# A change to a kernel

A Trainium2 kernel in raw Bass. Each change is traced through the code before it is run; then its result is given, and at the end why.

## The inputs

From the reference program:

~~~python
kernel_name = 'mk_decoder_postln_d2_seqx_r4_39d455'
~~~

The reference program's inputs, by name, type and shape:

~~~text
x: float32 [8, 256, 256]
ctx_768: float32 [8, 77, 192]
L0_attn_W_in: float32 [1024, 256]
L0_attn_conv_w: float32 [512, 4]
L0_attn_conv_b: float32 [512]
L0_attn_W_xproj: float32 [544, 512]
L0_attn_D: float32 [512]
L0_attn_W_out: float32 [256, 512]
L0_xattn_Wq: float32 [256, 1024]
L0_xattn_Wk: float32 [192, 1024]
L0_xattn_Wv: float32 [192, 1024]
L0_xattn_Wo: float32 [1024, 256]
L0_xattn_bo: float32 [256]
L0_ffn_w12: float32 [8, 512, 256]
L0_ffn_w3: float32 [8, 256, 256]
L0_ffn_shared_w1: float32 [1024, 256]
L0_ffn_shared_w2: float32 [1024, 256]
L0_ffn_shared_w3: float32 [256, 1024]
L0_ffn_router_w: float32 [8, 256]
L0_ffn_expert_bias: float32 [8]
L1_attn_w_qkv: float32 [768, 256]
L1_attn_w_out: float32 [256, 256]
L1_attn_b_out: float32 [256]
L1_xattn_Wq: float32 [256, 1024]
L1_xattn_Wk: float32 [192, 1024]
L1_xattn_Wv: float32 [192, 1024]
L1_xattn_Wo: float32 [1024, 256]
L1_xattn_bo: float32 [256]
L1_ffn_g_info: float32 [12, 2, 256]
L1_ffn_W_qkv: float32 [256, 768]
L1_ffn_W_proj: float32 [256, 256]
L1_ffn_b_proj: float32 [256]
~~~

## The kernel

This version passes the check below. Parts that the changes do not touch are left out, as marked.

~~~python
from contextlib import ExitStack
from itertools import chain
import numpy as np
import concourse.bass as bass
from concourse import mybir
F32 = mybir.dt.float32
F32R = mybir.dt.float32r
BF16 = mybir.dt.bfloat16
F16 = mybir.dt.float16
LIFT = float(10 * np.log(2.0))
ALU = mybir.AluOpType
ACT = mybir.ActivationFunctionType
AX = mybir.AxisListType
RMAX = bass.bass_isa.ReduceOp.max
P = 128
B, S, D, CK, CD = 8, 256, 256, 77, 192
# ... lines 17 to 21 left out
A = slice(None)
# ... lines 23 to 35 left out
    at, out = 0, {}
# ... lines 37 to 42 left out
P1, N1 = places(LAY1)
P1F, N1F = places(LAY1F)
PR, NR = places(LAYR)
PC, NC_ = places(LAYC)
# ... lines 47 to 50 left out
    def at(self, *step):
        return self.sem, self.value[step]
    def up(self, *step):
        self.n += 1
        assert self.value[step] == self.n, (step, self.n)
        return self.sem
# ... lines 57 to 62 left out
def pair_of(t, pl, name, c):
    return part(t[0], pl, name, c), part(t[1], pl, name, c)
def cols(t, *idx):
    return tuple(v[idx] for v in t)
def mm3(pe, o, l, r, start, stop):
    pe.matmul(o, l[0], r[0], start=start, stop=False)
    pe.matmul(o, l[0], r[1], start=False, stop=False)
    return pe.matmul(o, l[1], r[0], start=False, stop=stop)
def pause(n):
    for _ in range(n):
        yield
def beside(gens):
    gens = list(gens)
    while gens:
        for g in list(gens):
            try:
                next(g)
                yield
            except StopIteration:
                gens.remove(g)
def together(gens):
    for _ in beside(gens):
        pass
def program(nc, x_in, ctx_in, w0_in, w0f_in, wu_in, wr_in, w1_in, w1f_in, const_in, out, keep):
    es = ExitStack()
    with es:
        def sb(name, n, dt=F32, scope=es):
            return scope.enter_context(nc.sbuf_tensor(name, [P, n], dt))
        def sem(name):
            return es.enter_context(nc.semaphore(name))
# ... lines 93 to 105 left out
        vm, vmi, mhalf, lift = (part(cst, PC, n) for n in ("vm", "vmi", "half", "lift"))
        streams = []
        for i in range(2):
# ... lines 109 to 111 left out
            st.ps = es.enter_context(nc.psum_tensor(f"ps{i}", [P, 2048], F32))
# ... lines 113 to 115 left out
        def work(scope, phase, nf, nr):
            for st in streams:
                st.m[phase] = sb(f"m{phase}{st.i}", nf, F32, scope)
                st.r[phase] = sb(f"r{phase}{st.i}", nr, F32R, scope)
        def bank(st, i, n=512):
            return st.ps[:, 512 * i:512 * i + n]
        def pair(st, i):
            return st.ps[:, 1024 * i:1024 * (i + 1)]
# ... lines 124 to 130 left out
        w1, w1_raw = weights("w1", N1, phw)
        w1f = sb("w1f", N1F, F32, phw)
        ph2 = ExitStack()
        work(ph2, 2, 1024, 2048)
        xTall = tuple(sb(f"xTall{i}", 4096, F32R, ph2)[:, :].rearrange("p (k n) -> p k n", k=2) for i in range(2))
        gates = sb("gates", 128, F32, ph2)
        raw = sb("raw", 2 * UW, F32, ph2)
        uw = [tuple(sb(f"uw{i}{j}", UW, F32R, ph2) for j in range(2)) for i in range(2)]
        wr = sb("wr", NR, F32, ph2)
# ... lines 140 to 146 stand in the diff
        work(ph4, 4, 13168, 8432)
        onesr_t = sb("onesr", P, F32R, ph4)
        onesr = onesr_t[:, :]
        for st in streams:
            st.diag = sb(f"diag{st.i}", 128, F32R, ph4)
        ph4.close()
        d_cst, d_ctx, d_w0f, d_kv, d_wr, d_w1f, d_w1, d_wp, d_out = (
            sem(f"d_{n}") for n in ("cst", "ctx", "w0f", "kv", "wr", "w1f", "w1", "wp", "out"))
# ... lines 155 to 159 left out
        LN = ["add", "bs0", "bs1", "ba", "ln"]
# ... lines 161 to 174 left out
        G4 = range(4)
        XPE = ["v0", "v1", "k0", "k1", "xT", "q0", "q1", "s0", "s1", "s2", "s3", "t0", "t1", "o0", "t2", "o1", "t3", "o2", "o3", "y"]
        XACT = ["v0", "v1", "k0", "k1", "xT", "q0", "q1", "e0", "e1", "e2", "e3", "t0", "t1", "o0", "t2", "o1", "t3", "o2", "o3"]
        XDVE = ["xT", "m0", "u0", "m1", "u1", "n0", "r0", "m2", "u2", "n1", "r1", "m3", "u3", "n2", "r2", "n3", "r3", "o0", "o1", "o2", "o3", *LN]
        def xpool(L, b):
# ... lines 180 to 188 stand in the diff
            return [s for k in range(max(map(len, rows))) for r in rows if k < len(r) for s in r[k]]
        def a_rounds(i):
            pe = [[f"mx{i}{j}{g}"] for j, g in JG] + [[f"tr{i}"]] + [[]] * i
            ac = [[]] * 4 + [[f"Tr{i}"]] + [[]] * i
            dv = [[f"nm{i}{j}{g}"] for j, g in JG] + [[]] + [[]] * i
            for g in G4:
                pe += [[f"s{i}{g}"], [], [f"o{i}{g}"]]
# ... lines 196 to 205 stand in the diff
        M_PE = [[[f"mx{i}{j}{g}"] for j, g in JG] + [[f"tr{i}"]] for i in range(2)]
        M_ACT = [[[]] * 4 + [[f"Tr{i}"]] for i in range(2)]
        M_DVE = [[[f"nm{i}{j}{g}"] for j, g in JG] for i in range(2)]
        W_R = [tuple(r[5 + i:] for r in a_rounds(i)) for i in range(2)]
# ... lines 210 to 248 left out
        for st in streams:
            i, bs = st.i, st.batches
            st.l0_pe = Signal(sem(f"l0_pe{i}"), steps(["xT", "xb", "z", "proj", "bc", "y"], bs))
            st.l0_act = Signal(sem(f"l0_act{i}"), steps(["xT", "xb", "z", "xc", "xr", "B", "abs", "exp", "ln", "y"], bs))
            st.l0_dve = Signal(sem(f"l0_dve{i}"), steps(["z0", "xT", *CONV, "xr", "Bc", "g", "sp", "dl", "yf", "y", *LN], bs))
# ... lines 254 to 260 left out
            st.moe_pe = Signal(sem(f"moe_pe{i}"), [(b, "xT") for b in bs] + moe_pe())
            st.gate_pe = Signal(sem(f"gate_pe{i}"), [(b, "sc") for b in bs])
            st.moe_act = Signal(sem(f"moe_act{i}"), [(b, "xT") for b in bs] + [(*t, s) for t in MOE for s in ("silu", "hi")])
# ... lines 264 to 268 left out
            st.a_pe = Signal(sem(f"a_pe{i}"), steps(A1PE, bs))
            st.a_act = Signal(sem(f"a_act{i}"), steps(A1ACT, bs))
            st.a_dve = Signal(sem(f"a_dve{i}"), steps(A1DVE, bs))
            st.a_pool = Signal(sem(f"a_pool{i}"), steps(["z0", "z", "bias", "ve", "rs"], bs))
            st.q_pe = Signal(sem(f"q_pe{i}"), steps(["xT", "qkv"], bs))
            st.q_act = Signal(sem(f"q_act{i}"), steps(["xT", "c0", "c1", "c2"], bs))
            st.q_dve = Signal(sem(f"q_dve{i}"), steps(["xT", "sq", "qg", "dq", "gq", "sc", "sim"], bs))
            st.q_pool = Signal(sem(f"q_pool{i}"), steps(["bias", "pow"], bs))
            st.f_pe = Signal(sem(f"f_pe{i}"), ffn_steps("pe", bs))
            st.f_act = Signal(sem(f"f_act{i}"), [("bd0",), *ffn_steps("act", bs)])
# ... lines 279 to 285 stand in the diff
        def c4(v):
            return v.rearrange("p (c n) -> p c n", c=4)
        def l0_views(st):
            v = Stream()
# ... lines 290 to 292 left out
            v.xr = tuple(c4(r[:, 1024 * i:1024 * (i + 1)]) for i in (0, 1))
            v.yr = tuple(c4(r[:, 1024 * i:1024 * (i + 1)]) for i in (2, 3))
            v.win, v.wxp, v.wout = pair_of(w0, P0, "win", 2), pair_of(w0, P0, "wxp", 4), pair_of(w0, P0, "wout", 4)
            v.cv = part(w0f, P0F, "conv", 4)
            return v
        def x_views(st, L):
            v = Stream()
            phase = 3 if L else 1
            m, r = st.m[phase], st.r[phase]
            v.V = m[0:CK, 0:1024]
            v.Kf = m[:, 1024:2256]
            v.K = v.Kf.rearrange("p (c n) -> p c n", c=8)
# ... lines 305 to 312 stand in the diff
            v.wq, v.wo, v.bo = pair_of(w, pl, "wq", 2), pair_of(w, pl, "wo", 8), part(wf, plf, "bo")
            wkv = part(wf, plf, "wkv", 3)
# ... lines 315 to 336 stand in the diff
            m, r, n = st.m[4], st.r[4], b // 2 % 2
            v.qp = m[:, 0:2048].rearrange("p (j h n) -> p j h n", j=2, h=16)
            v.kp = m[:, 2048:4096].rearrange("p (j h n) -> p j h n", j=2, h=16)
            v.vas = [m[:, a:a + 816].bitcast(BF16).rearrange("p (k h i n) -> p k h i n", k=2, h=16, i=3) for a in (4096, 4912)]
            v.va = v.vas[n]
            v.qx = m[0:32, 5728:6752].rearrange("p (h n) -> p h n", h=16)
            v.rawf = m[:, 6752:8288]
            v.raw = k2(v.rawf)
            px = ctxT[:, 512 * st.i:512 * st.i + 512]
            v.pxf, v.pxh, v.pxl = px[:, 0:256], px[:, 256:384].bitcast(F16), px[:, 384:512].bitcast(F16)
# ... lines 347 to 360 left out
        def half_of(st, v, i):
            h = Stream()
            h.i, h.va, h.o = i, v.va[:, :, 8 * i:8 * i + 8, :, :], v.o[:, :, 128 * i:128 * i + 128]
            h.qp, h.kp = (w[:, :, 8 * i:8 * i + 8, :] for w in (v.qp, v.kp))
            h.qT, h.kT = (w[:, 4 * i:4 * i + 4, :] for w in (v.qT, v.kT))
            h.pf, h.ph, h.pl = v.p[i]
            h.s3 = st.sm[:, 64 + 80 * i:132 + 80 * i].rearrange("p (j a n) -> p j a n", j=2, a=2)
            h.rc = st.sm[:, 224 + 4 * i:228 + 4 * i].rearrange("p (j a) -> p j a", j=2)
            return h
# ... lines 370 to 374 left out
        wao, wfq, wfp = pair_of(w1, P1, "wqkv", 2), pair_of(w1, P1, "fqkv", 2), pair_of(wp, {"p": (0, 512)}, "p", 2)
        def ln_room(st, room=None):
# ... lines 377 to 453 left out
        def _(pe):
            def tp(o, i, n=128):
                return pe.transpose(o, i, ident[0:n, 0:n])
# ... lines 457 to 462 left out
            def l0(st, b):
# ... lines 464 to 469 left out
                xT = xT_of(st, 1)
# ... lines 471 to 504 left out
            def xattn(st, b, L):
                v, sig, act_, dve_ = x_views(st, L), st.x_pe[L], st.x_act[L], st.x_dve[L]
                mix_dve = st.a_dve if L else st.l0_dve
                xT = xT_of(st, 3 if L else 1)
# ... lines 509 to 561 left out
                def weigh_values(g):
                    for hh in range(4):
                        h = 4 * g + hh
                        r = 64 * (hh % 2)
                        m = pe.matmul(bank(st, 2 + g % 2)[r:r + 64, 256 * (hh // 2):256 * (hh // 2) + 256], v.V[:, 64 * h:64 * h + 64], v.PT[g % 2][:, 256 * hh:256 * hh + 256], start=True, stop=True)
                    m.then_inc(sig.up(b, f"o{g}"), 1)
# ... lines 568 to 664 left out
            def qkv(st, b, w, sig, dve_):
                xT = xT_of(st, 3)
# ... lines 667 to 674 left out
            def turn(st, hv, s, step):
                i = hv.i
                for c in range(4):
                    for j in range(2):
                        m = tp(pair(st, i)[:, c * 256 + j * 128:c * 256 + (j + 1) * 128], s[:, j, 2 * c:2 * c + 2, :].rearrange("p h n -> p (h n)"))
                m.then_inc(step, 1)
            def maxima(st, b, hv, K, sig, act_, dve_, ready, also=()):
                i, qT, kT = hv.i, hv.qT, hv.kT
# ... lines 683 to 699 left out
            def weigh(st, b, hv, K, sig, act_, dve_, vok, front=None, guard=None):
                i, qT, kT = hv.i, hv.qT, hv.kT
# ... lines 702 to 704 left out
                for g in G4:
                    if g:
                        pe.wait_ge(*dve_.at(b, f"s3{i}{g - 1}"))
                        if g == 1 and front is not None:
                            pe.wait_ge(*act_.at(front, f"Tk{i}"))
                        if g == 2 and front is not None:
                            pe.wait_ge(*act_.at(front, f"Tq{i}"))
# ... lines 712 to 723 left out
                    if front is not None and g < 2:
                        pe.wait_ge(*act_.at(front, f"{('Tk', 'Tq')[g]}{i}"))
# ... lines 726 to 737 left out
            def project(st, b, v, w, sig, dve_):
                for c in range(2):
                    for j in range(2):
                        m = tp(bank(st, 0)[:, c * 256 + j * 128:c * 256 + (j + 1) * 128], v.o[:, j, c * 128:(c + 1) * 128])
                m.then_inc(sig.up(b, "oT"), 1)
                yield
                pe.wait_ge(*dve_.at(b, "oT"))
                for j in range(2):
                    for c in range(2):
# ... lines 747 to 752 stand in the diff
                if b >= 2:
# ... lines 754 to 780 stand in the diff
                turn_x(st, b, st.q_pe)
                qkv(st, b, wfq, st.q_pe, st.q_dve)
                yield
                yield
            def second(st):
                for b in st.batches:
# ... lines 787 to 793 stand in the diff
                v, sig, act_, dve_ = f_views(st, b), st.f_pe, st.f_act, st.f_dve
                hs = [half_of(st, v, i) for i in range(2)]
                yield
                pe.wait_ge(*dve_.at(b, "xq"))
                for i in range(2):
# ... lines 799 to 802 left out
                    turn(st, hs[i], hs[i].kp, sig.up(b, f"tk{i}"))
                    yield
                for i in range(2):
                    if b >= 2:
                        pe.wait_ge(*act_.at(b - 2, f"e{i}1"))
                    else:
                        pe.wait_ge(*act_.at(b, f"Tk{i}"))
# ... lines 810 to 851 left out
            def fa(st, b):
# ... lines 853 to 858 left out
                hs = [half_of(st, v, i) for i in range(2)]
# ... lines 860 to 876 left out
        def _(act):
            def copy(o, i):
                return act.activation(o, i, ACT.Copy)
# ... lines 880 to 1002 left out
            def weights1():
# ... lines 1004 to 1011 left out
                copy(wp[0][:, :], wp_raw[:, :]).then_inc(w1s["hi"].up("wp"), 1)
                yield
            def gating(st):
                for n, b in enumerate(st.batches):
# ... lines 1016 to 1018 left out
                    act.activation(st.sm[:, 32:48], bank(st, 1)[:, 0:16], ACT.Tanh, scale=0.5).then_inc(st.gate_act.up(b, "th"), 1)
# ... lines 1020 to 1023 left out
            def stack(q, qp, kp, sig, b):
                for j in range(2):
                    qh = qp[:, j, :, 0:32].rearrange("p h (a n) -> p h a n", a=2).bitcast(F32R)
                    copy(qh, q[:, j, 0:16, :].unsqueeze(2).to_broadcast([P, 16, 2, 16]))
                    kh = kp[:, j, :, 0:64].rearrange("p h (a n) -> p h a n", a=2)[:, :, :, 0:16].bitcast(F32R)
                    copy(kh, q[:, j, 16:32, :].unsqueeze(2).to_broadcast([P, 16, 2, 16])).then_inc(sig.up(b, f"st{j}"), 1)
            def turned(st, b, i, d, sig, pe_, step):
                act.wait_ge(*pe_.at(b, "t" + step[1:]))
                copy(d.rearrange("p c n -> p (c n)"), pair(st, i)).then_inc(sig.up(b, step), 1)
            def maxima(st, b, hv, sig, pe_):
                yield from pause(4)
                turned(st, b, hv.i, hv.qT, sig, pe_, f"Tr{hv.i}")
                yield
            def weigh(st, b, hv, scale, sig, pe_, dve_, before=None):
                i = hv.i
                yield from pause(i)
                for g in G4:
                    act.wait_ge(*pe_.at(b, f"s{i}{g}"))
                    if g:
                        act.wait_ge(*pe_.at(b, f"o{i}{g - 1}"))
                    elif before is not None:
                        act.wait_ge(*pe_.at(before, f"o{i}3"))
                    act.activation(hv.ph.rearrange("p (a n) -> p a n", a=2), pair(st, i).rearrange("p (a n) -> p a n", a=2), ACT.Exp, scale=scale, bias=lift)
                    act.activation(hv.pf, pair(st, i).rearrange("p (a n) -> p a n", a=2), ACT.Exp, scale=scale, bias=lift).then_inc(sig.up(b, f"e{i}{g}"), 1)
                    yield from pause(3)
            def project(st, b, v, sig, pe_):
                act.wait_ge(*pe_.at(b, "oT"))
# ... lines 1051 to 1056 stand in the diff
                    act.wait_ge(*st.q_dve.at(b - 2, "sim"))
                    act.wait_ge(d_kp[st.i], 16 * (b // 2))
# ... lines 1059 to 1080 stand in the diff
                act.wait_ge(*st.x_dve[1].at(b, "ln"))
                turned_x(st, b, xT_of(st, 3)[0], pe_, sig)
                qkv = k2(st.m[3][:, 1024:2560])
                act.wait_ge(*pe_.at(b, "qkv"))
                for j in range(2):
                    copy(qkv[:, j, 0:512], bank(st, 2 + j)).then_inc(sig.up(b, f"c{j}"), 1)
                copy(qkv[:, :, 512:768], k2(bank(st, 1))).then_inc(sig.up(b, "c2"), 1)
                yield
                yield
            def second(st):
                for b in st.batches:
# ... lines 1092 to 1098 stand in the diff
                act.activation(bdf[:, 0:128], ident, ACT.Copy, scale=0.0)
                act.activation(bdf[:, 128:240], ident[:, 0:112], ACT.Copy, scale=0.0).then_inc(st.f_act.up("bd0"), 1)
            copy(onesr, ones).then_inc(onesr_ok.up("onesr"), 1)
            def front(st, b):
                v, sig, pe_, dve_ = f_views(st, b), st.f_act, st.f_pe, st.f_dve
                hs = [half_of(st, v, i) for i in range(2)]
# ... lines 1105 to 1116 left out
                act.wait_ge(*dve_.at(b, "tl"))
                copy(v.va[:, :, :, 0, 0:16], vraw).then_inc(sig.up(b, "vh"), 1)
                act.wait_ge(*dve_.at(b, "vr"))
                copy(v.va[:, :, :, 1, 0:16], vraw).then_inc(sig.up(b, "vm"), 1)
# ... lines 1121 to 1123 left out
            def register_maxima(st, b, v):
# ... lines 1125 to 1129 left out
                src = bank(st, 0)[:, 0:256].rearrange("p (c n) -> p c n", c=8)
                copy(v.bd[0:64, :, 0:8], src[0:64, :, 0:8])
                copy(v.bd[64:128, :, 8:16], src[64:128, :, 0:8]).then_inc(sig.up(b, "bd"), 1)
                yield from pause(4)
            def registers(st, b, v):
# ... lines 1135 to 1139 left out
                act.activation(v.pxf, bank(st, 0)[:, 0:256], ACT.Exp, scale=0.25, bias=lift).then_inc(sig.up(b, "re"), 1)
                yield
                yield
            def fa(st, b):
# ... lines 1144 to 1147 left out
                hs = [half_of(st, v, i) for i in range(2)]
# ... lines 1149 to 1161 left out
        def _(dve):
            def tt(o, a, b_, op):
                return dve.tensor_tensor(o, a, b_, op)
# ... lines 1165 to 1170 left out
            def reduce(o, i, op, **kw):
                return dve.tensor_reduce(o, i, AX.X, op, **kw)
# ... lines 1173 to 1175 left out
            def layernorm(st, b, sig, pool_, ps=None, room=None):
                xb = xb_of(b)
                s6, mv, rs = ln_room(st, room)
                if ps is not None:
                    tt(xb, ps, xb, ALU.add).then_inc(sig.up(b, "add"), 1)
                    dve.wait_ge(*sig.at(b, "add"))
                for j in range(2):
                    dve.bn_stats(s6[:, j, :], xb[:, j, :]).then_inc(sig.up(b, f"bs{j}"), 1)
                for j in range(2):
                    dve.wait_ge(*sig.at(b, f"bs{j}"))
                    g = dve.bn_aggr(mv[:, j, :], s6[:, j, :])
                g.then_inc(sig.up(b, "ba"), 1)
                yield
                dve.wait_ge(*pool_.at(b, "rs"))
                for j in range(2):
                    n = ts(xb[:, j, :], xb[:, j, :], mv[:, j, 0:1], rs[:, j:j + 1], ALU.subtract, ALU.mult)
                n.then_inc(sig.up(b, "ln"), 1)
# ... lines 1193 to 1238 left out
            def xattn(st, b, L):
# ... lines 1240 to 1244 left out
                def shift(u):
                    dve.wait_ge(*pe_.at(b, f"s{u}"))
                    src = pair(st, u % 2).rearrange("p (a n) -> p a n", a=2)[:, :, 0:308].rearrange("p a (h n) -> p a h n", h=4)
                    mx = v.mx[u].rearrange("p (a h) -> p a h", a=2)
# ... lines 1249 to 1322 left out
            def gating(st):
                sm, sig = st.sm, st.moe_dve
# ... lines 1325 to 1360 left out
            tt(gsq, gvec, gvec, ALU.mult).then_inc(gsum.up("sq"), 1)
            dve.wait_ge(*gsum.at("sq"))
            reduce(gg, gsq.rearrange("p (h n) -> p h n", h=16), ALU.add).then_inc(gsum.up("gg"), 1)
            def stack(q, qp, kp, sig, act_, b):
                for j in range(2):
                    dve.wait_ge(*act_.at(b, f"st{j}"))
                    tt(qp[:, j, :, 32:48].bitcast(F32R), q[:, j, 0:16, :], qp[:, j, :, 0:16], ALU.subtract)
                    t = tt(kp[:, j, :, 16:32].bitcast(F32R), q[:, j, 16:32, :], kp[:, j, :, 0:16], ALU.subtract)
                t.then_inc(sig.up(b, "tl"), 1)
            def maxima(st, b, hv, sig, pe_, turned_at):
                i = hv.i
                dve.wait_ge(*turned_at)
                for j, g in JG:
                    dve.wait_ge(*pe_.at(b, f"mx{i}{j}{g}"))
                    reduce(hv.qp[:, j, 4 * g:4 * g + 4, 48].rearrange("p (c a) -> p a c", a=2),
                           pair(st, i).rearrange("p (a c n) -> p a c n", a=2, c=2), ALU.max, negate=True).then_inc(sig.up(b, f"nm{i}{j}{g}"), 1)
                    yield
                yield
            def weigh(st, b, hv, sig, pe_, act_):
# ... lines 1380 to 1382 left out
                for g in G4:
                    yield
                    dve.wait_ge(*act_.at(b, f"e{i}{g}"))
                    tt(pl, hv.pf, ph, ALU.subtract).then_inc(sig.up(b, f"pl{i}{g}"), 1)
# ... lines 1387 to 1389 left out
                    reduce(hv.s3.rearrange("p j a n -> p (j a) n"), ob, ALU.add).then_inc(sig.up(b, f"s3{i}{g}"), 1)
                    dve.wait_ge(*sig.at(b, f"s3{i}{g}"))
                    dve.reciprocal(hv.rc, hv.s3[:, :, :, 16]).then_inc(sig.up(b, f"rc{i}{g}"), 1)
                    dve.wait_ge(*sig.at(b, f"rc{i}{g}"))
                    tt(hv.o[:, :, 32 * g:32 * g + 32].rearrange("p j (a n) -> p j a n", a=2), hv.s3[:, :, :, 0:16],
                       hv.rc.unsqueeze(3).to_broadcast([P, 2, 2, 16]), ALU.mult).then_inc(sig.up(b, f"on{i}{g}"), 1)
                    yield
            def project(st, b, v, sig, pe_, act_, pool_, bias):
                dve.wait_ge(*act_.at(b, "oT"))
                tt(v.oT[1], k2(bank(st, 0)), v.oT[0].bitcast(F32), ALU.subtract).then_inc(sig.up(b, "oT"), 1)
                yield
# ... lines 1401 to 1434 stand in the diff
                qq, dq = k2(st.sm[:, 32:64]), k2(st.sm[:, 64:96])
                turned_x(st, b, xT_of(st, 3), act_, sig)
                yield
                dve.wait_ge(*act_.at(b, "c1"))
                qv = qkv[:, :, 0:256]
                tt(sq, qv, qv, ALU.mult).then_inc(sig.up(b, "sq"), 1)
                tt(qg, qv, gvec.unsqueeze(1).to_broadcast([P, 2, 256]), ALU.mult).then_inc(sig.up(b, "qg"), 1)
                dve.wait_ge(*sig.at(b, "qg"))
                reduce(qq, sq.rearrange("p j (h n) -> p j h n", h=16), ALU.add)
                reduce(dq, qg.rearrange("p j (h n) -> p j h n", h=16), ALU.add).then_inc(sig.up(b, "dq"), 1)
                dve.wait_ge(*sig.at(b, "dq"))
                dve.wait_ge(*gsum.at("gg"))
                tt(qq, qq, gg.unsqueeze(1).to_broadcast([P, 2, 16]), ALU.mult).then_inc(sig.up(b, "gq"), 1)
                dve.wait_ge(*st.q_pool.at(b, "pow"))
                tt(dq, dq, qq, ALU.mult).then_inc(sig.up(b, "sc"), 1)
                dve.wait_ge(*sig.at(b, "sc"))
                reduce(sim[:, 2 * b:2 * b + 2], dq, ALU.add).then_inc(sig.up(b, "sim"), 1)
                yield
            def second(st):
                for b in st.batches:
                    yield from a1(st, b)
                    yield from xattn(st, b, 1)
                    yield from fq(st, b)
            together([*[second(st) for st in streams], *[chain(*[norm_only(st, b) for b in st.batches[1:]]) for st in streams]])
            last_q(dve)
            ts(sim, sim, 1.0 / 16.0, None, ALU.mult).then_inc(pick.up(0), 1)
            dve.wait_ge(*pick.at(0))
            tt(tmp16, sim, vm, ALU.mult).then_inc(pick.up(1), 1)
            dve.wait_ge(*pick.at(1))
            stt(tmpb, vmi, -BIG, tmp16, ALU.mult, ALU.add)
            stt(tmp16, vmi, BIG, tmp16, ALU.mult, ALU.add).then_inc(pick.up(2), 1)
            dve.wait_ge(*pick.at(2))
            reduce(ext[:, 0:1], tmpb, ALU.max)
            reduce(ext[:, 1:2], tmp16, ALU.min, negate=True).then_inc(pick.up(3), 1)
            dve.wait_ge(*pick_all.at("max"))
            tt(den, ext2[:, 0:1], ext2[:, 1:2], ALU.add)
            ts(tmp16, sim, ext2[:, 1:2], None, ALU.add).then_inc(pick.up(4), 1)
            dve.wait_ge(*pick.at(4))
            ts(den, den, 0.9, None, ALU.mult).then_inc(pick.up(5), 1)
# ... lines 1474 to 1546 left out
            def fa(st, b):
# ... lines 1548 to 1553 left out
                hs = [half_of(st, v, i) for i in range(2)]
# ... lines 1555 to 1573 left out
        def _(pool):
# ... lines 1575 to 1583 left out
            def layernorm(st, b, dve_, sig, room=None):
                s6, mv, rs = ln_room(st, room)
                pool.wait_ge(*dve_.at(b, "ba"))
                pool.tensor_scalar(rs, mv[:, :, 1], EPS, None, ALU.add).then_inc(sig.up(b, "ve"), 1)
                pool.wait_ge(*sig.at(b, "ve"))
                pool.tensor_tensor(rs, rs, mhalf[:, 0:2], ALU.pow).then_inc(sig.up(b, "rs"), 1)
                yield
# ... lines 1591 to 1630 left out
            def split_unit(n):
                i = n % 2
                pool.wait_ge(*unit["hi"].at(n))
                pool.tensor_tensor(uw[i][1][:, :], raw[:, UW * i:UW * (i + 1)], uw[i][0][:, :].bitcast(F32), ALU.subtract).then_inc(unit["lo"].up(n), 1)
            split_unit(0)
            split_unit(1)
            def moe(st):
                hf = st.m[2][:, 0:1024]
                for turn, (n, k) in enumerate(MOE):
# ... lines 1640 to 1642 left out
                    pool.tensor_tensor(st.r[2][:, 1024:2048], hf, st.r[2][:, 0:1024].bitcast(F32), ALU.subtract).then_inc(st.moe_pool.up(n, k, "lo"), 1)
                    yield
                yield
            def weights1():
                yield
                yield
                for a in range(0, N1, 960):
                    pool.wait_ge(*w1s["hi"].at(a))
                    pool.tensor_tensor(w1[1][:, a:a + 960], w1_raw[:, a:a + 960], w1[0][:, a:a + 960].bitcast(F32), ALU.subtract).then_inc(w1s["lo"].up(a), 1)
# ... lines 1652 to 1654 left out
                pool.tensor_tensor(wp[1][:, :], wp_raw[:, :], wp[0][:, :].bitcast(F32), ALU.subtract).then_inc(w1s["lo"].up("wp"), 1)
                yield
            together([*[moe(st) for st in streams], weights1()])
            def norm_only(st, b):
                yield from layernorm(st, b, st.n_dve, st.n_pool, n_room(st))
                yield
            together([norm_only(st, st.batches[0]) for st in streams])
            last_moe(pool)
            pool.wait_ge(d_w1f, 16)
            def a1(st, b):
                v, sig = a_views(st), st.a_pool
# ... lines 1666 to 1679 stand in the diff
                sig = st.q_pool
                qq = k2(st.sm[:, 32:64])
                pool.wait_ge(*st.x_dve[1].at(b, "ln"))
                add_bias(st, b, part(w1f, P1F, "fb"), st.q_pe, sig)
                yield
                pool.wait_ge(*st.q_dve.at(b, "gq"))
                pool.tensor_tensor(qq, qq, k2(mhalf), ALU.pow).then_inc(sig.up(b, "pow"), 1)
                yield
            def second(st):
                for b in st.batches:
                    yield from a1(st, b)
                    yield from xattn(st, b, 1)
                    yield from fq(st, b)
            together([*[second(st) for st in streams], *[chain(*[norm_only(st, b) for b in st.batches[1:]]) for st in streams]])
            last_q(pool)
            for st in streams:
                v, sig = f_views(st, st.i), st.f_pool
                pool.memset(v.qp[:, :, :, 48:64], 0.0)
                pool.memset(v.kp[:, :, :, 48:64], 0.0).then_inc(sig.up("z"), 1)
# ... lines 1699 to 1702 left out
                pool.memset(v.kp[:, :, :, 48:49], 1.0).then_inc(sig.up("clean"), 1)
# ... lines 1704 to 1729 left out
def kernel(**inputs):
# ... lines 1731 to 1746 left out
    s1 = a["L0_ffn_shared_w1"].T.reshape(2, P, 4, 256)
    s2 = a["L0_ffn_shared_w2"].T.reshape(2, P, 4, 256)
    s12 = np.concatenate([s1, s2], 3).transpose(2, 0, 1, 3)
    s3 = a["L0_ffn_shared_w3"].T.reshape(4, 2, P, 256)
    up = np.concatenate([w12, s12], 0).transpose(2, 0, 1, 3).reshape(P, NU, 1024)
# ... lines 1752 to 1754 left out
    w1 = np.concatenate([rows(a["L1_attn_w_qkv"].T), rows(a["L1_attn_w_out"].T), rows(a["L1_xattn_Wq"]), rows(a["L1_xattn_Wo"]),
# ... lines 1756 to 1767 left out
    args = [nc.dram_tensor(k, v.shape, F32, kind="ExternalInput").ap() for k, v in arrays.items()]
    args.append(nc.dram_tensor("out_dram", (B * S, D), F32, kind="ExternalOutput").ap())
    args.append(nc.dram_tensor("keep_dram", (B, P, 1536), F32, kind="Internal").ap())
# ... lines 1771 to 1773 left out
~~~

## The check

Each version is built for the chip and then run in the instruction-level simulator with its race detector on. The run must end, and the outputs must be finite and agree with the reference within bounds. A version can fail by a data race, a semaphore race, a deadlock, NaN or inf, wrong values, a read of memory that it has not written, or a refusal by the build. The simulator fills memory that was never written with NaN and refuses most reads of bytes that still belong to an earlier tile. The race detector takes semaphore waits and drains, with what follows from them, as order. Queue order serves between TensorE's matmuls and transposes, except in the row-tile case below; on another engine it does not order a compute instruction's write after an earlier compute instruction's read, whatever the distance. It also counts as data races, when nothing orders them, two engines on one PSUM bank and 32-partition quadrant, reads included; two matmuls from different row tiles of one tiling mode into one bank and quadrant; and two Pool instructions in which different Q7 cores both read or both write the same 16 partitions, the cores being counted from each operand's start partition. A wait on an engine's compute instruction covers its earlier compute instructions. Most reads of SBUF or PSUM bytes last written under another tensor's name are refused, padding included.

## Change 1, to the kernel above

~~~diff
--- before.py
+++ after.py
@@ -140,7 +140,7 @@
         rwr = tuple(sb(f"rwr{j}", 16, F32R, ph2) for j in range(2))
         ph2.close()
         ph3 = ExitStack()
-        work(ph3, 3, 6960, 5120)
+        work(ph3, 3, 8192, 4096)
         ph3.close()
         phw.close()
         ph4 = ExitStack()
@@ -180,9 +180,11 @@
             return [*(["kz"] if L or b < 2 else []), "bias", "p0", "p1", "p2", "p3", "ve", "rs"]
         def steps(names, batches, *head):
             return [(*head, b, s) for b in batches for s in names]
-        A1PE = ["xT", "qkv", "tq1", "tq0", "tk1", "tk0"]
-        A1ACT = ["xT", "st0", "st1", "vh", "vm", "Tq1", "Tq0", "Tk1", "Tk0"]
-        A1DVE = ["xT", "c", "a0", "t0", "a1", "t1", "tl", "vr", "vl"]
+        MX, EXP = [f"mx{c}" for c in G4], [f"e{u}" for u in range(8)]
+        SPE = ["s0", "s1", "s2", "o0", "s3", "s4", "o1", "s5", "s6", "o2", "s7", "o3"]
+        A1PE = ["xT", "qkv", "tk", "tq", *MX, "t2", *SPE, "t3", "oT", "y"]
+        A1ACT = ["xT", "va", "Tk", "Tq", "T2", *EXP, "oT"]
+        A1DVE = ["xT", "c", "a0", "t0", "a1", "t1", *[f"nm{c}" for c in G4], *[f"ot{c}" for c in G4], "rc", "on", "oT", *LN]
         JG = [(j, g) for j in range(2) for g in range(2)]
         def turns(parts, lags):
             rows = [[[]] * lag + p for p, lag in zip(parts, lags)]
@@ -196,10 +198,6 @@
                 ac += [[f"e{i}{g}"], [], []]
                 dv += [[], [f"pl{i}{g}"], [f"s3{i}{g}", f"rc{i}{g}", f"on{i}{g}"]]
             return pe, ac, dv
-        AR = [a_rounds(i) for i in range(2)]
-        A1PE = A1PE + turns([r[0] for r in AR], (0, 0)) + ["oT", "y"]
-        A1ACT = A1ACT + turns([r[1] for r in AR], (0, 0)) + ["oT"]
-        A1DVE = A1DVE + turns([r[2] for r in AR], (0, 0)) + ["oT", *LN]
         F_PE = [[], ["tk0"], ["tk1"], ["tq0"], ["tq1"]]
         F_ACT = [["st0", "st1"], ["Tk0"], ["Tk1"], ["vh", "vm", "Tq0"], ["Tq1"]]
         F_DVE = [["z", "tl", "f", "qx", "xq"], [], [], ["vr", "vl"], []]
@@ -279,7 +277,7 @@
             st.f_dve = Signal(sem(f"f_dve{i}"), ffn_steps("dve", bs))
             st.f_pool = Signal(sem(f"f_pool{i}"), [("z",), ("clean",), *steps(["ve", "rs"], bs)])
         def xT_of(st, phase):
-            a = 3072 if phase == 1 else 0
+            a = 0 if phase == 4 else 3072
             return tuple(st.r[phase][:, a + 512 * i:a + 512 * (i + 1)].rearrange("p (k n) -> p k n", k=2) for i in range(2))
         def k2(v):
             return v.rearrange("p (k n) -> p k n", k=2)
@@ -305,8 +303,7 @@
             v.QT = m[:, 2256:4304].rearrange("p (c n) -> p c n", c=8)
             v.PT = [m[0:CK, 2256 + 1024 * i:3280 + 1024 * i] for i in range(2)]
             v.Pf = [m[:, 4304 + 616 * u:4920 + 616 * u] for u in range(4)]
-            a = 1024 if L else 0
-            v.OT = tuple(r[:, a + 2048 * i:a + 2048 + 2048 * i].rearrange("p (c n) -> p c n", c=8) for i in range(2))
+            v.OT = tuple(r[:, 2048 * i:2048 + 2048 * i].rearrange("p (c n) -> p c n", c=8) for i in range(2))
             v.mx, v.rc = ([st.sm[:, a + 8 * u:a + 8 * u + 8] for u in range(4)] for a in (32, 64))
             v.at = (0, 2, 3, 1) if L else (0, 1, 2, 3)
             w, pl, wf, plf = (w1, P1, w1f, P1F) if L else (w0, P0, w0f, P0F)
@@ -315,22 +312,21 @@
             v.kw = [(wkv[:, 0, :], 0), (wkv[:, 2, :], B * CP)]
             v.vw = [(wkv[:, 1, :], 0), (wkv[:, 2, :], 2 * B * CP)]
             return v
+        def attn_views(v, st, m, r, p, o):
+            v.QK = m[:, 0:2048].rearrange("p (j h n) -> p j h n", j=2, h=32)
+            v.qT, v.kT = (m[:, a:a + 1024].rearrange("p (c n) -> p c n", c=4) for a in (2048, 3072))
+            v.P = [m[:, a:a + 1024] for a in (p, p + 1024, p + 2048)]
+            v.OT = m[:, o:o + 1024].rearrange("p (c n) -> p c n", c=4)
+            v.o = k2(m[:, o + 1024:o + 1536])
+            v.oT = tuple(k2(r[:, 512 * i:512 * (i + 1)]) for i in range(2))
+            v.rc = st.sm[:, 64:96].rearrange("p (j h) -> p j h", j=2)
         def a_views(st):
             v = Stream()
             m, r = st.m[3], st.r[3]
-            v.qp = m[:, 0:2048].rearrange("p (j h n) -> p j h n", j=2, h=16)
-            v.kp = m[:, 2048:4096].rearrange("p (j h n) -> p j h n", j=2, h=16)
-            v.va = m[:, 4096:4912].bitcast(BF16).rearrange("p (k h i n) -> p k h i n", k=2, h=16, i=3)
-            v.qT, v.kT = (r[:, a:a + 2048].rearrange("p (c n) -> p c n", c=8) for a in (1024, 3072))
-            v.oT = tuple(k2(r[:, 1024 + 512 * i:1536 + 512 * i]) for i in range(2))
-            v.o = k2(m[:, 4912:5424])
-            v.t1 = m[:, 4912:5936].rearrange("p (j h n) -> p j h n", j=2, h=32)
-            v.t2 = m[:, 5936:6448].rearrange("p (h n) -> p h n", h=32)
-            v.vf = m[:, 6448:6960].rearrange("p (k h n) -> p k h n", k=2, h=16)
-            v.p = []
-            for i in range(2):
-                q, k = (w[:, :, 8 * i:8 * i + 8, :].rearrange("p j h n -> p j (h n)") for w in (v.qp, v.kp))
-                v.p.append((k, q[:, 0, :].bitcast(F16), q[:, 1, :].bitcast(F16)))
+            attn_views(v, st, m, r, 5120, 0)
+            v.va = m[:, 4096:5120].rearrange("p (k h n) -> p k h n", k=2, h=16)
+            v.t1 = m[:, 5120:6144].rearrange("p (j h n) -> p j h n", j=2, h=32)
+            v.t2 = m[:, 6144:6656].rearrange("p (h n) -> p h n", h=32)
             return v
         def f_views(st, b):
             v = Stream()
@@ -747,6 +743,60 @@
                         m = mm3(pe, bank(st, 1)[:, j * 256:(j + 1) * 256], cols(v.oT, A, c, slice(j * 128, (j + 1) * 128)), cols(w, A, c), c == 0, c == 1)
                 m.then_inc(sig.up(b, "y"), 1)
                 yield
+            def turn_heads(st, o, v, h0, step):
+                for c in range(4):
+                    for j in range(2):
+                        m = tp(o[:, c * 256 + j * 128:c * 256 + (j + 1) * 128], v.QK[:, j, h0 + 4 * c:h0 + 4 * c + 4, :].rearrange("p h n -> p (h n)"))
+                m.then_inc(step, 1)
+            def maxima_of(st, b, v, sig, dve_):
+                for c in range(4):
+                    if c:
+                        pe.wait_ge(*dve_.at(b, f"nm{c - 1}"))
+                    for j in range(2):
+                        for a in range(4):
+                            r = 32 * a
+                            m = pe.matmul(bank(st, a)[:, 256 * j:256 * j + 256], v.qT[r:r + 32, c, 128 * j:128 * j + 128], v.kT[r:r + 32, c, :], start=True, stop=True)
+                    m.then_inc(sig.up(b, f"mx{c}"), 1)
+                    yield
+                pe.wait_ge(*dve_.at(b, "nm3"))
+            def attend(st, b, v, sig, act_, dve_, first):
+                def weigh_values(c):
+                    pe.wait_ge(*act_.at(b, f"e{2 * c + 1}"))
+                    if c > 1:
+                        pe.wait_ge(*dve_.at(b, f"ot{c - 2}"))
+                    for k in range(2):
+                        for a in range(4):
+                            w = v.P[(2 * c + a // 2) % 3].rearrange("p (a k n) -> p a k n", a=2, k=2)
+                            m = pe.matmul(bank(st, 2 + c % 2)[32 * a:32 * a + 32, 0:256], v.va[:, k, 4 * c + a, :], w[:, a % 2, k, :], start=k == 0, stop=k == 1)
+                    m.then_inc(sig.up(b, f"o{c}"), 1)
+                for u in range(8):
+                    pe.wait_ge(*(act_.at(b, f"e{u - 1}") if u else first))
+                    for k in range(2):
+                        for a in range(2):
+                            r = 64 * (u % 2) + 32 * a
+                            m = pe.matmul(bank(st, a)[:, 256 * k:256 * k + 256], v.kT[r:r + 32, u // 2, 128 * k:128 * k + 128], v.qT[r:r + 32, u // 2, :], start=True, stop=True)
+                    m.then_inc(sig.up(b, f"s{u}"), 1)
+                    if u and u % 2 == 0:
+                        weigh_values(u // 2 - 1)
+                    yield
+                weigh_values(3)
+            def turn_out(st, b, v, sig):
+                for c in range(4):
+                    for j in range(2):
+                        m = tp(bank(st, j)[:, 128 * c:128 * c + 128], v.OT[:, c, 128 * j:128 * j + 128])
+                m.then_inc(sig.up(b, "t3"), 1)
+            def project_out(st, b, v, w, sig, dve_):
+                for c in range(2):
+                    for j in range(2):
+                        m = tp(bank(st, 2)[:, c * 256 + j * 128:c * 256 + (j + 1) * 128], v.o[:, j, c * 128:(c + 1) * 128])
+                m.then_inc(sig.up(b, "oT"), 1)
+                yield
+                pe.wait_ge(*dve_.at(b, "oT"))
+                for j in range(2):
+                    for c in range(2):
+                        m = mm3(pe, bank(st, 1)[:, j * 256:(j + 1) * 256], cols(v.oT, A, c, slice(j * 128, (j + 1) * 128)), cols(w, A, c), c == 0, c == 1)
+                m.then_inc(sig.up(b, "y"), 1)
+                yield
             def a1(st, b):
                 v, sig, act_, dve_ = a_views(st), st.a_pe, st.a_act, st.a_dve
                 pe.wait_ge(*st.n_dve.at(b, "ln"))
@@ -754,27 +804,26 @@
                     pe.wait_ge(*st.q_dve.at(b - 2, "sim"))
                     pe.wait_ge(*st.q_act.at(b - 2, "c2"))
                 turn_x(st, b, sig)
+                yield
                 qkv(st, b, wao, sig, dve_)
-                yield from pause(3)
-                pe.wait_ge(*dve_.at(b, "tl"))
+                yield
+                yield
+                pe.wait_ge(*dve_.at(b, "t1"))
                 pe.wait_ge(*st.a_pool.at(b, "z"))
-                hs = [half_of(st, v, i) for i in range(2)]
-                turn(st, hs[1], hs[1].qp, sig.up(b, "tq1"))
-                yield
-                pe.wait_ge(*dve_.at(b, "vr"))
-                turn(st, hs[0], hs[0].qp, sig.up(b, "tq0"))
-                yield
-                pe.wait_ge(*act_.at(b, "Tq1"))
-                turn(st, hs[1], hs[1].kp, sig.up(b, "tk1"))
-                yield
-                pe.wait_ge(*act_.at(b, "Tq0"))
-                turn(st, hs[0], hs[0].kp, sig.up(b, "tk0"))
-                yield
-                yield from beside([chain(maxima(st, b, hv, 49, sig, act_, dve_, act_.at(b, f"Tk{hv.i}")),
-                                         weigh(st, b, hv, 49, sig, act_, dve_, dve_.at(b, "vl"))) for hv in hs])
-                for i in range(2):
-                    pe.wait_ge(*dve_.at(b, f"on{i}3"))
-                yield from project(st, b, v, pair_of(w1, P1, "wao", 2), sig, dve_)
+                turn_heads(st, pair(st, 0), v, 16, sig.up(b, "tk"))
+                turn_heads(st, pair(st, 1), v, 0, sig.up(b, "tq"))
+                yield
+                pe.wait_ge(*act_.at(b, "Tq"))
+                yield from maxima_of(st, b, v, sig, dve_)
+                turn_heads(st, pair(st, 1), v, 0, sig.up(b, "t2"))
+                yield
+                yield from attend(st, b, v, sig, act_, dve_, act_.at(b, "T2"))
+                yield
+                pe.wait_ge(*dve_.at(b, "ot3"))
+                turn_out(st, b, v, sig)
+                yield
+                pe.wait_ge(*dve_.at(b, "on"))
+                yield from project_out(st, b, v, pair_of(w1, P1, "wao", 2), sig, dve_)
                 yield
             def fq(st, b):
                 pe.wait_ge(*st.x_dve[1].at(b, "ln"))
@@ -787,7 +836,7 @@
                     yield from a1(st, b)
                     yield from xattn(st, b, 1)
                     yield from fq(st, b)
-            together([*[second(st) for st in streams], *[pause(6) for st in streams]])
+            together([second(st) for st in streams])
             last_q(pe)
             pe.wait_ge(*onesr_ok.at("onesr"))
             def front(st, b):
@@ -1051,6 +1100,19 @@
                 copy(v.oT[0], k2(bank(st, 0))).then_inc(sig.up(b, "oT"), 1)
                 yield
                 yield
+            def attend(st, b, v, sig, pe_):
+                for u in range(8):
+                    act.wait_ge(*pe_.at(b, f"s{u}"))
+                    if u > 2:
+                        act.wait_ge(*pe_.at(b, f"o{(u - 3) // 2}"))
+                    act.activation(v.P[u % 3], pair(st, 0), ACT.Exp, scale=0.25).then_inc(sig.up(b, f"e{u}"), 1)
+                    yield
+            def turned_heads(st, b, o, i, sig, pe_, step):
+                act.wait_ge(*pe_.at(b, "t" + step[1:]))
+                copy(o.rearrange("p c n -> p (c n)"), pair(st, i)).then_inc(sig.up(b, step), 1)
+            def project_out(st, b, v, sig, pe_):
+                act.wait_ge(*pe_.at(b, "oT"))
+                copy(v.oT[0], k2(bank(st, 2))).then_inc(sig.up(b, "oT"), 1)
             def a1(st, b):
                 v, sig, pe_, dve_ = a_views(st), st.a_act, st.a_pe, st.a_dve
                 if b >= 2:
@@ -1059,22 +1121,22 @@
                 turned_x(st, b, xT_of(st, 3)[0], pe_, sig)
                 yield
                 yield
-                act.wait_ge(*dve_.at(b, "t1"))
-                stack(v.t1, v.qp, v.kp, sig, b)
-                yield
+                act.wait_ge(*pe_.at(b, "qkv"))
                 act.wait_ge(*st.a_pool.at(b, "z"))
-                copy(v.va[:, :, :, 0, 0:16], bank(st, 1).rearrange("p (k h n) -> p k h n", k=2, h=16)).then_inc(sig.up(b, "vh"), 1)
-                act.wait_ge(*dve_.at(b, "vr"))
-                copy(v.va[:, :, :, 1, 0:16], v.vf).then_inc(sig.up(b, "vm"), 1)
-                hs = [half_of(st, v, i) for i in range(2)]
-                for i in (1, 0):
-                    turned(st, b, i, hs[i].qT, sig, pe_, f"Tq{i}")
-                    yield
-                for i in (1, 0):
-                    turned(st, b, i, hs[i].kT, sig, pe_, f"Tk{i}")
-                    yield
-                yield from beside([chain(maxima(st, b, hv, sig, pe_), weigh(st, b, hv, 0.25, sig, pe_, dve_)) for hv in hs])
-                yield from project(st, b, v, sig, pe_)
+                copy(v.va[:, :, :, 0:16], bank(st, 1).rearrange("p (k h n) -> p k h n", k=2, h=16)).then_inc(sig.up(b, "va"), 1)
+                yield
+                turned_heads(st, b, v.kT, 0, sig, pe_, "Tk")
+                turned_heads(st, b, v.qT, 1, sig, pe_, "Tq")
+                yield
+                yield from pause(4)
+                turned_heads(st, b, v.qT, 1, sig, pe_, "T2")
+                yield
+                yield from attend(st, b, v, sig, pe_)
+                yield
+                yield
+                project_out(st, b, v, sig, pe_)
+                yield
+                yield
                 yield
             def fq(st, b):
                 sig, pe_ = st.q_act, st.q_pe
@@ -1092,7 +1154,7 @@
                     yield from a1(st, b)
                     yield from xattn(st, b, 1)
                     yield from fq(st, b)
-            together([*[second(st) for st in streams], *[pause(6) for st in streams]])
+            together([second(st) for st in streams])
             last_q(act)
             for st in streams:
                 bdf = st.r[4][:, 0:240]
@@ -1401,34 +1463,59 @@
                 dve.wait_ge(*pe_.at(b, "y"))
                 dve.wait_ge(*bias)
                 yield from layernorm(st, b, sig, pool_, k2(bank(st, 1)))
+            def maxima_of(st, b, v, sig, pe_):
+                for c in range(4):
+                    dve.wait_ge(*pe_.at(b, f"mx{c}"))
+                    reduce(v.QK[:, :, 4 * c:4 * c + 4, 16].rearrange("p j a -> p a j"), st.ps[:, :].rearrange("p (a j n) -> p a j n", a=4, j=2),
+                           ALU.max, negate=True).then_inc(sig.up(b, f"nm{c}"), 1)
+                    yield
+            def out_of(st, b, v, sig, pe_, c):
+                dve.wait_ge(*pe_.at(b, f"o{c}"))
+                dve.tensor_copy(v.OT[:, c, :], bank(st, 2 + c % 2)[:, 0:256]).then_inc(sig.up(b, f"ot{c}"), 1)
+            def divide(st, b, v, sig, pe_):
+                dve.wait_ge(*pe_.at(b, "t3"))
+                src = pair(st, 0).rearrange("p (j h n) -> p j h n", j=2, h=16)
+                dve.reciprocal(v.rc, src[:, :, :, 16]).then_inc(sig.up(b, "rc"), 1)
+                dve.wait_ge(*sig.at(b, "rc"))
+                tt(v.o.rearrange("p j (h n) -> p j h n", h=16), src[:, :, :, 0:16], v.rc.unsqueeze(3).to_broadcast([P, 2, 16, 16]), ALU.mult).then_inc(sig.up(b, "on"), 1)
+            def project_out(st, b, v, sig, pe_, act_, pool_, bias):
+                dve.wait_ge(*act_.at(b, "oT"))
+                tt(v.oT[1], k2(bank(st, 2)), v.oT[0].bitcast(F32), ALU.subtract).then_inc(sig.up(b, "oT"), 1)
+                yield
+                dve.wait_ge(*pe_.at(b, "y"))
+                dve.wait_ge(*bias)
+                yield from layernorm(st, b, sig, pool_, k2(bank(st, 1)))
+                yield
             def a1(st, b):
                 v, sig, pe_, act_ = a_views(st), st.a_dve, st.a_pe, st.a_act
                 if b >= 2:
                     dve.wait_ge(d_kp[st.i], 16 * (b // 2))
                 turned_x(st, b, xT_of(st, 3), act_, sig)
                 yield
+                yield
                 dve.wait_ge(*pe_.at(b, "qkv"))
+                dve.wait_ge(*st.a_pool.at(b, "z"))
                 qk = pair(st, 1).rearrange("p (j h n) -> p j h n", j=2, h=32)
                 tt(v.t1, qk, ropec.unsqueeze(2).to_broadcast([P, 2, 32, 16]), ALU.mult).then_inc(sig.up(b, "c"), 1)
                 for j in range(2):
                     tt(v.t2[:, :, 0:8], qk[:, j, :, 8:16], ropes[:, j, 0:8].unsqueeze(1).to_broadcast([P, 32, 8]), ALU.mult)
                     tt(v.t2[:, :, 8:16], qk[:, j, :, 0:8], ropes[:, j, 8:16].unsqueeze(1).to_broadcast([P, 32, 8]), ALU.mult).then_inc(sig.up(b, f"a{j}"), 1)
                     dve.wait_ge(*sig.at(b, f"a{j}"))
-                    tt(v.t1[:, j, :, :], v.t1[:, j, :, :], v.t2, ALU.add).then_inc(sig.up(b, f"t{j}"), 1)
+                    tt(v.QK[:, j, :, 0:16], v.t1[:, j, :, :], v.t2, ALU.add).then_inc(sig.up(b, f"t{j}"), 1)
                     dve.wait_ge(*sig.at(b, f"t{j}"))
                 yield
-                stack(v.t1, v.qp, v.kp, sig, act_, b)
-                yield
-                dve.wait_ge(*act_.at(b, "vh"))
-                vp = bank(st, 1).rearrange("p (k h n) -> p k h n", k=2, h=16)
-                tt(v.vf, vp, v.va[:, :, :, 0, 0:16], ALU.subtract).then_inc(sig.up(b, "vr"), 1)
-                dve.wait_ge(*act_.at(b, "vm"))
-                tt(v.va[:, :, :, 2, 0:16], v.vf, v.va[:, :, :, 1, 0:16], ALU.subtract).then_inc(sig.up(b, "vl"), 1)
-                yield from pause(4)
-                hs = [half_of(st, v, i) for i in range(2)]
-                yield from beside([chain(maxima(st, b, hv, sig, pe_, pe_.at(b, f"tk{hv.i}")), weigh(st, b, hv, sig, pe_, act_)) for hv in hs])
-                yield from project(st, b, v, sig, pe_, act_, st.a_pool, st.a_pool.at(b, "bias"))
-                yield
+                yield
+                yield from maxima_of(st, b, v, sig, pe_)
+                yield
+                for u in range(8):
+                    if u and u % 2 == 0:
+                        out_of(st, b, v, sig, pe_, u // 2 - 1)
+                    yield
+                out_of(st, b, v, sig, pe_, 3)
+                yield
+                divide(st, b, v, sig, pe_)
+                yield
+                yield from project_out(st, b, v, sig, pe_, act_, st.a_pool, st.a_pool.at(b, "bias"))
             def fq(st, b):
                 sig, pe_, act_, m = st.q_dve, st.q_pe, st.q_act, st.m[3]
                 qkv, sq, qg = k2(m[:, 1024:2560]), k2(m[:, 0:512]), k2(m[:, 512:1024])
@@ -1666,14 +1753,13 @@
                 if b >= 2:
                     pool.wait_ge(*st.q_dve.at(b - 2, "sim"))
                     pool.wait_ge(d_kp[st.i], 16 * (b // 2))
-                pool.memset(v.qp[:, :, :, 48:64], 0.0)
-                pool.memset(v.kp[:, :, :, 48:64], 0.0)
-                pool.memset(v.va[:, :, :, 1:3, 16:17], 0.0)
-                pool.memset(v.va[:, :, :, 0:1, 16:17], 1.0).then_inc(sig.up(b, "z0"), 1)
+                pool.memset(v.QK[:, :, :, 16:32], 0.0)
+                pool.memset(v.va[:, :, :, 17:32], 0.0)
+                pool.memset(v.va[:, :, :, 16:17], 1.0).then_inc(sig.up(b, "z0"), 1)
                 pool.wait_ge(*sig.at(b, "z0"))
-                pool.memset(v.kp[:, :, :, 48:49], 1.0).then_inc(sig.up(b, "z"), 1)
+                pool.memset(v.QK[:, :, 16:32, 16:17], 1.0).then_inc(sig.up(b, "z"), 1)
                 add_bias(st, b, part(w1f, P1F, "bao"), st.a_pe, sig)
-                yield from pause(7 + 35 + 1)
+                yield from pause(20)
                 yield from layernorm(st, b, st.a_dve, sig)
                 yield
             def fq(st, b):
~~~

### Trace

**Step 1. The diff, hunk by hunk.**
- `work(ph3, 3, 8192, 4096)`: the widths of `m3` and `r3`, per stream.
- `A1PE`, `A1ACT`, `A1DVE` rewritten; the `AR` lines removed.
- `xT_of`: phase 3 now takes offset 3072.
- `x_views`: the layer 1 `OT` starts at 0 of `r3`.
- `attn_views`/`a_views`: `QK` 0:2048, `qT` 2048, `kT` 3072, `va` 4096:5120, three `P` slots from 5120, `OT` 0:1024, `o` 1024:1536, `oT` in `r` 0:1024, `t1` 5120, `t2` 6144.
- PE: `turn_heads`, `maxima_of`, `attend`, `turn_out`, `project_out`, and a new `a1`.
- ACT: a direct `Exp`, one `va` copy, three head copies, new `a1`.
- DVE: maxima over all four banks, `out_of`, `divide`, new `a1`.
- Pool: memsets of `QK` and `va`, a shorter pause.

**Step 2. Space and views.** Each stream goes from 6960+5120 = 12080 to 12288 words, which is 1664 bytes more over two streams. `weights`, `N1F` and the fixed tensors are left out, so the total cannot be formed. Inside `m3` the last `P` slot ends at 5120+3072 = 8192, exactly the width. `QK` is 2·32·32 = 2048, and `va` is 2·16·32 = 1024. In `r3`, `xT` ends at 3072+1024 = 4096.

**Step 3. Signal order.** Does the code raise in list order? PE: `xT, qkv, tk, tq, mx0..3, t2`. Then `attend` raises `s0 s1 s2 o0 s3 s4 o1 s5 s6 o2 s7 o3`, since `weigh_values(u // 2 - 1)` follows `s2`, `s4` and `s6`; this equals `SPE`. Then `t3, oT, y`. ACT: `xT, va, Tk, Tq, T2, e0..e7, oT`. DVE: `xT c a0 t0 a1 t1`, four `nm`, four `ot`, `rc, on, oT`, then `LN`. All three agree.

**Step 4. Front of `a1`: PSUM by bank.** After `qkv`, DVE reads `qk = pair(st, 1)`, which is banks 2 and 3. ACT reads the value part:
`copy(v.va[:, :, :, 0:16], bank(st, 1).rearrange(...))`, which is bank 1.

PE's next writes are:
`pe.wait_ge(*dve_.at(b, "t1"))`
`pe.wait_ge(*st.a_pool.at(b, "z"))`
`turn_heads(st, pair(st, 0), v, 16, sig.up(b, "tk"))`.

`pair(st, 0)` is `st.ps[:, 0:1024]`, banks 0 and 1. In `turn_heads` the column is c·256 + j·128. For c = 0 and 1 this is 0 to 511, bank 0; for c = 2 it is 512 and 640, for c = 3 it is 768 and 896, all in bank 1. So PE overwrites the bank that ACT's `va` copy reads.

**Step 5. Does anything order that read before the write?** The `va` copy raises `a_act` at `(b, "va")`. PE's waits before `tk` are on `t1` and `z`; no printed line between `qkv` and `tk` waits on `act_`. Transitively, DVE's path to `t1` waits on ACT's `xT`, on `qkv` and on `z` (for b ≥ 2 first on `d_kp`), then only on its own `a0`, `t0`, `a1`. ACT's `xT` precedes `va` in ACT's queue, so it does not cover it. Pool's `z` follows the memsets and, for b ≥ 2, the waits on `sim` of b − 2 and on `d_kp`, none of which follows this batch's `va`. Hence no path runs from `va` to `tk`.

The removed code had one: the first turn went to `pair(st, 1)`, and the turn into `pair(st, 0)` came after `pe.wait_ge(*dve_.at(b, "vr"))`. That `vr` followed DVE's wait on ACT's `vh` and was itself the last reader of bank 1. That wait went with the block. PE's first ACT wait is now `pe.wait_ge(*act_.at(b, "Tq"))`, after both turns have been issued.

The two yields in PE's `a1` only shape the interleaving of the streams. The Trainium skill's PSUM page says that TensorE writing and ScalarE reading one bank and quadrant must be kept apart by semaphores and that the hardware does not arbitrate. The copy and the transposes cover all 128 partitions, so every quadrant is shared. This is an unordered write after read on every batch.

**Step 6. Could `qkv` itself hold the missing wait?** Part of its body is left out, but it runs before `qkv` is signalled, and the ACT copy waits for that signal. A wait on `va` there would be a cycle, so it cannot supply the order.

**Step 7. Maxima.** Row tile a writes bank a only, for both j, so two row tiles never share a bank. Round c waits for `nm{c-1}`. The reduce input is [P,4,2,256], the output [P,4,2] into column 16 of the query heads. Before that the column is 0 against the key's 1.0, so the first product is plain q·k, and `t2` carries the negated maximum. ACT's `T2` rewrites `qT` after `t2`, whose completion covers the `mx` reads. These agree.

**Step 8. `attend`.** u = 0 uses rows 0 and 32 into banks 0 and 1; u = 1 uses rows 64 and 96 into the same banks, a change of row tile. The wait on `e{u-1}`, which itself follows `s{u-1}`, separates them. For the slots: u = 3 reuses slot 0 after `o0`, u = 5 slot 2 after `o1`, u = 7 slot 1 after `o2`. Each `o` is issued before the `s` that its ACT waiter needs, so one stream alone makes no cycle. In `weigh_values`, column tile a writes quadrant a of bank 2 + c%2, with `start` on k = 0 in each quadrant and `ot{c-2}` awaited. Sound.

**Step 9. Output.** `OT` overwrites `QK` after `o0`, which follows `t2` on PE. `turn_out` writes banks 0 and 1 after `e7`; `divide` reads them, and PE waits for `on`. `project_out` uses bank 2, after `ot3`, and puts `y` in bank 1 only after `on`. DVE's multiply has one PSUM tensor input, which is legal.

**Step 10. Reuse between phases.** For b ≥ 2 Pool and ACT wait for `sim` of b − 2 and for `d_kp`; DVE waits for `d_kp`, and for Pool's `z` before it writes `m3`. The layer 1 `OT` covers the old `xT` bytes as layer 0 already lays them out; the writers in `xattn` are partly left out, but their `o` signals come after PE's `q` reads.

**Step 11. Weighing.** The race of step 5 is forecast as first and certain: ACT's read of bank 1 for `va` against PE's `tk` transposes into bank 1, from the first `a1` of each stream. If the copy is late the values are wrong as well, but the detector needs no bad timing. Space and the interleaving of the two streams remain as smaller doubts.

Verdict before the run: it fails with a data race (chance of passing: 4 in 100).

### Result

The version failed with a data race.

~~~text
PsumBankConflict: PSUM bank conflict (core 0): PE WRITE(ps0) and the earlier Activation READ(ps0) both use PSUM bank 1, partitions 0-31, and nothing orders them: the earlier instruction is Activation instruction #390 and engine PE is only synchronized with Activation instructions through #389.
Prior Instruction I-13546 : ACT Activation wait:S[a_pool0]>=2 out=[dt.float32@m30_set+4096:[[8192, 128], [32, 32], [1, 16]]] in=[dt.float32@ps0_set+512:[[2048, 128], [1, 512]], 0, 1, 0] func=ActivationFunctionType.Copy  update:S[a_act0]++1
Current Instruction I-5839 :  PE Matmult out=[dt.float32@ps0_set+512:[[2048, 128], [1, 128]]] in=[dt.float32@cst_set:[[449, 128], [1, 128]], dt.float32@m30_set+768:[[8192, 128], [1, 128]]] start_tensor_calc=True stop_tensor_calc=True is_transpose=True tile_size=(128, 128) tile_position=(0, 0) 
~~~

## Trying a fix

Steps 4 and 5 found this fault. Activation #390 is the `va` copy: it reads `ps0_set+512`, bank 1, and writes `m30_set+4096`. The PE instruction is a `tk` transpose into that bank; PE is synchronized only through #389. A wait on `va` before `tk` is needed.

~~~diff
--- before.py
+++ after.py
@@ -811,4 +811,5 @@
                 pe.wait_ge(*dve_.at(b, "t1"))
                 pe.wait_ge(*st.a_pool.at(b, "z"))
+                pe.wait_ge(*act_.at(b, "va"))
                 turn_heads(st, pair(st, 0), v, 16, sig.up(b, "tk"))
                 turn_heads(st, pair(st, 1), v, 0, sig.up(b, "tq"))
~~~

The wait orders the read of bank 1 before the first transpose there, in both streams and every batch. It closes no cycle: `va` needs only `qkv` and Pool's `z`, both earlier, and ACT issues it one round before PE's `tk`. Signal counts and space stay unchanged. The later bank handovers are covered by `Tq`, `nm3`, `T2`, `ot3` and `on`. What remains is a hidden fault in left-out lines, such as `xattn` or `n_room`. Chance of passing: 83 in 100.

The patched version passed the check.

The patched version passed the check, so the order that `va` gives is enough there; it was not run on a chip. The one line cures the fault and leaves the rest of the change in place. The forecast's "covered by `Tq`, `nm3`, `T2`, `ot3` and `on`" is incomplete: the `tq` turn into banks 2 and 3 rests on `t1`, and the rounds inside `maxima_of` and `attend` rest on `nm0` to `nm2`, on `e0` to `e6`, and on `ot0` and `ot1`.

## Why change 1 failed

The rule is that a TensorE write and a ScalarE read of one bank and quadrant need an order between them. It comes from the message and from the Trainium skill's PSUM page, by which the two at the same time raise `PSUM_COLLISION`. Before the change the `vr` chain protected bank 1. The fault can show on a chip too: in the changed version nothing makes PE wait for the copy, and a late copy would also read transposed heads as values.

The trace in hindsight. Steps 4 and 5 decided it, by placing the turn's columns in banks and finding no path from `va` to `tk`. Step 5's "PE's first ACT wait is now" the one on `Tq` is not exact: for b ≥ 2 PE's `a1` begins with a wait on `st.q_act.at(b - 2, "c2")`. That signal comes before `va`, so the finding stands.

Step 6 rested on `qkv`'s partly omitted body, step 2 on an unformed total and step 10 on omitted `xattn` lines. The pass of the patched version settles space, and it settles interleaving and reuse for the simulator only.

To carry over. When a rewrite removes a block that waited on another engine's PSUM read, list every access by another engine to the banks and quadrants that the next TensorE write covers, and find an order, direct or through other engines, from each one to that write.
